# A conditioned transformer block with causal attention and a gated MLP

A Trainium2 kernel in Tile, and a series of changes to it. Each change is traced through the code, then its result is given.

The input is cut into 16 blocks of 512 tokens, two for each of the 8 batch rows. A main generator, `linear`, walks the step lists in `plan` (loads, projections, MLP parts), while `attend` emits the attention of one block after another, and planned clocks in `now`, `written` and `left` choose which thread emits next. Most projections are built from seven block products in `strassen`, whose last two products run in a side thread, `tail`. TensorE writes PSUM tiles, VectorE, ScalarE and GpSimd do the elementwise work, and DMAs move weights, rows and results. Tile supplies the semaphores and slots, and gates such as `("free for k", n)`, held at `NEVER` until `attend` sets them, decide when a step may be emitted.

## The inputs

The reference program's inputs, by name, type and shape:

~~~text
x: float32 [8, 1024, 512]
cond_1024: float32 [8, 512]
L0_cond_Wqkv: float32 [512, 1536]
L0_cond_Wproj: float32 [512, 512]
L0_cond_bproj: float32 [512]
L0_cond_W1: float32 [512, 2048]
L0_cond_b1: float32 [2048]
L0_cond_W2: float32 [2048, 512]
L0_cond_b2: float32 [512]
L0_cond_g1: float32 [512]
L0_cond_be1: float32 [512]
L0_cond_g2: float32 [512]
L0_cond_be2: float32 [512]
L0_cond_Wada: float32 [512, 3072]
L0_cond_bada: float32 [3072]
~~~

## The kernel

This version passes the check below. Parts that the changes do not touch are left out, as marked.

~~~python
from contextlib import ExitStack
import concourse.bass as bass
import concourse.tile as tile
from concourse import mybir
from concourse.bass import ts
from concourse.masks import make_causal_mask, make_identity
from concourse._compat import with_exitstack
F32 = mybir.dt.float32
BF16 = mybir.dt.bfloat16
AF = mybir.ActivationFunctionType
ALU = mybir.AluOpType
AX = mybir.AxisListType
PSUM = bass.MemoryType.PSUM
H = 16
EPS = 1e-5
MASKED = -1e30
@with_exitstack
def kernel_body(
    ctx: ExitStack,
    tc: tile.TileContext,
    x: bass.AP,
    cond: bass.AP,
# ... lines 23 to 36 left out
):
    nc = tc.nc
    B, T, D = x.shape
    HD = W1.shape[1]
    P = 128
    hd = D // H
    scale = float(hd) ** -0.5
    TB = 512
    NTT = TB // P
    NHALF = T // TB
    NC = D // P
    NF = HD // P
    HPG = P // hd
    NMOD = 6 * NC
    NQ = HD // D
    HB = D // 2
    RING = 9
    const = ctx.enter_context(tc.tile_pool(name="const", bufs=1))
    wp = ctx.enter_context(tc.tile_pool(name="wp", bufs=RING))
    kvp = ctx.enter_context(tc.tile_pool(name="kvp", bufs=3))
    act = ctx.enter_context(tc.tile_pool(name="act", bufs=2))
    xrp = ctx.enter_context(tc.tile_pool(name="xrp", bufs=1))
    pp = ctx.enter_context(tc.tile_pool(name="pp", bufs=1))
    rowp = ctx.enter_context(tc.tile_pool(name="rowp", bufs=1))
    tmp = ctx.enter_context(tc.tile_pool(name="tmp", bufs=2))
    small = ctx.enter_context(tc.tile_pool(name="small", bufs=2))
    kept = ctx.enter_context(tc.tile_pool(name="kept", bufs=1, space=bass.MemoryType.DRAM))
    ps_st = ctx.enter_context(tc.tile_pool(name="ps_st", bufs=1, space=PSUM))
    ps_po = ctx.enter_context(tc.tile_pool(name="ps_po", bufs=1, space=PSUM))
    ps_l = ctx.enter_context(tc.tile_pool(name="ps_l", bufs=1, space=PSUM))
    ctx.enter_context(tc.manual_schedule())
    blocks = [(b, h) for b in range(B) for h in range(NHALF)]
    NB = len(blocks)
# ... lines 70 to 73 left out
    NEVER = float("inf")
    SYNC, PIPE, SWITCH, TABLE = 100, 250, 150, 1283
    COLUMN = 0.84
# ... lines 77 to 85 left out
    def note(engine, ns, reads=(), writes=(), port=False):
        start = max(now[engine], due(reads, writes))
        if port:
            start = max([start] + [b for a, b in pool_spans if a <= start < b])
        end = start + ns
        now[engine] = end
        if engine == "POOL":
            pool_spans.append((start, end))
            del pool_spans[:-16]
        for k in reads:
            left[k] = max(left.get(k, 0.0), end + SYNC)
        for k in writes:
            written[k] = end + SYNC
        return end
    def note_pe(ns, form, reads=(), writes=()):
        now["PE"] = max(now["PE"], due(reads, writes))
        if shape[0] != form:
            shape[0] = form
            now["PE"] += SWITCH
        note("PE", ns, reads)
        spent[0] += ns
        for k in writes:
            written[k] = now["PE"] + PIPE
    def note_act(ns, func, reads=(), writes=()):
        if func is not None and table[0] != func:
            table[0] = func
            ns += TABLE
        note("ACT", ns, reads, writes)
    def exp_table():
        if table[0] != "exp":
            nc.scalar.preload_act_table_set("natural_log_exp_and_others")
    def sooner(reads, writes, dve, act):
        t = due(reads, writes)
        return "DVE" if max(now["DVE"], t) + dve <= max(now["ACT"], t) + act else "ACT"
    margin = [1500]
    def either(out, a, b, op, reads, writes):
        n = 1
        for d in out.shape[1:]:
            n *= d
        on_dve, on_pool = 60 + 1.24 * n, 120 + 2.28 * n
        t = due(reads, writes)
        if max(now["DVE"], t) + on_dve + margin[0] < max(now["POOL"], t) + on_pool:
            nc.vector.tensor_tensor(out, a, b, op)
            note("DVE", on_dve, reads, writes, port=True)
# ... lines 130 to 132 left out
    banks = [ps_l.tile([P, TB], F32, tag=f"l{i}", name=f"bank_{i}") for i in range(3)]
    live = [False] * len(banks)
    BANK = "a bank"
    def bank_at():
        free = [left.get(("l", i), 0.0) for i in range(3) if not live[i]]
        return min(free, default=NEVER)
    def lin_bank():
        i = min(
            (i for i in range(3) if not live[i]),
            key=lambda i: left.get(("l", i), 0.0),
        )
        live[i] = True
        return i
    def copy_out(dst, bank, src, writes=(), last=True):
        key = ("l", bank)
        if sooner([key], writes, 690, 585) == "DVE":
            nc.vector.tensor_copy(dst, src)
            note("DVE", 690, [key], writes)
        else:
            nc.scalar.copy(dst, src)
            note_act(585, None, [key], writes)
        live[bank] = not last
    def combine_out(out, bank, src, other, reads=(), writes=(), op=ALU.add, last=True):
        nc.vector.tensor_tensor(out, src, other, op)
        note("DVE", 690, [("l", bank), *reads], writes)
        live[bank] = not last
    def matmul(ps, lhsT, rhs, start, stop, reads=(), bank=None):
        for j in range(HPG):
            r = slice(j * hd, (j + 1) * hd)
            nc.tensor.matmul(
                ps[r, :], lhsT[:, r], rhs, start=start, stop=stop, skip_group_check=True
            )
        n = 1
        for d in rhs.shape[1:]:
            n *= d
        note_pe(2 * COLUMN * n, "columns", reads, [] if bank is None else [("l", bank)])
    MM = 853
    TR = 108
    def rows_of(w, i, k):
        r0 = (i * NC + k) * P
        return w[r0 : r0 + P, :]
    def quarter(w, i, kh, fh):
        r0, f0 = kh * HB, i * D + fh * HB
        if w is W2:
            r0, f0 = kh * (HD // 2) + i * HB, fh * HB
        return w[r0 : r0 + HB, f0 : f0 + HB].rearrange("(k p) n -> p k n", p=P)
    def mlp_steps(n):
        return [("u", n, i) for i in range(NQ)] + [("d", n, part) for part in range(4)]
    plan = {
        -1: [("mod", 1), ("turn",), ("mod", 0), ("sums", "k", 0), ("at", 0)]
        + [("load_xa", 1), ("sums", "q", 0), ("k", 0), ("norm_a", 1), ("q", 0), ("columns",)]
        + [("sums", "v", 0), ("at", 1), ("v", 0)],
        0: [("load_xa", 2), ("preps",), ("k", 1), ("norm_a", 2), ("gates", "a"), ("q", 1)]
        + [("mod", 4), ("at", 2), ("v", 1), ("mod", 3), ("gates", "m")],
    }
    late = []
    for w in range(1, NB):
        n = w - 1
        m = mlp_steps(n)
        even = blocks[n][1] == 0
        rows_a = [("rows", blocks[n][0], "a")] if even else []
        rows_m = [("rows", blocks[n][0], "m")] if even else []
        own = m[:1] + ([("load_xa", w + 2)] if w + 2 < NB else []) + m[1:3]
        own += [("norm_a", w + 2)] if w + 2 < NB else []
        if w == NB - 1:
            steps = late[:1] + [("load_xr", n)] + rows_a + [("proj", n), ("mt", n)] + late[1:]
            steps += [("v", w)] + rows_m + own + m[3:6]
            late = m[6:]
        else:
            steps = late + [("v", w), ("load_xr", n)] + rows_a + [("proj", n), ("k", w + 1)]
            if w == 1:
                steps = [("load_xr", n)] + rows_a + [("k", w + 1), ("proj", n)]
            steps += [("mt", n), ("q", w + 1)] + rows_m + own
            at = [("at", w + 2)] if w + 2 < NB else []
            if blocks[w][1] == 0:
                late = m[3:4] + at + m[4:]
            else:
                steps += m[3:4] + at + m[4:6]
                late = m[6:]
        plan[w] = steps
    n = NB - 1
    plan[NB] = [("load_xr", n), late[0], ("beside", ("proj", n)), late[1], ("mt", n)] + mlp_steps(n)
    plain_proj = (NB - 2, NB - 1)
    kept_sums = {}
    column_source = {"k": (Wqkv, 1), "q": (Wqkv, 0), "v": (Wqkv, 2)}
    def source_of(step):
        kind = step[0]
        if kind == "u":
            return W1, step[-1]
        if kind == "proj":
            return Wproj, 0
        return column_source[kind]
    ORDER = ("A11", "A12", "S2", "S1", "S3", "S4", "A22")
    DOWN_ORDER = (("A11", "S1"), ("S4", "A12"), ("S2",), ("S3", "A22"))
    AT = {"A11": (0, 0), "A12": (1, 0), "A22": (1, 1)}
    FULL = {"A11": (0, 0), "A12": (1, 0), "A21": (0, 1), "A22": (1, 1)}
    RAW = ((0, 0), (1, 0), (0, 1), (1, 1))
    GATES = {"a": (2, bproj), "m": (5, None)}
    def raw_step(step):
        return step[0] in ("k", "q", "v") and step[1] == 0
    def pieces_of(step):
# ... lines 234 to 238 left out
        if kind == "gates":
            return [(Wada, GATES[step[1]][0], kh, fh) for kh, fh in RAW]
        if kind == "beside":
            return pieces_of(step[1])
        if kind == "proj" and step[1] not in plain_proj:
            return [(Wproj, 0, *AT[a]) if a in AT else (Wproj, 0, a) for a in ORDER]
        if kind == "proj":
            return [(Wproj, 0, k) for k in range(NC)]
        if kind == "d":
# ... lines 248 to 259 left out
        return []
    order = [at for w in range(-1, NB + 1) for step in plan[w] for at in pieces_of(step)]
    costs = {"at": 16 * TR, "mt": 16 * TR, "gates": 4 * MM, "mod": 4 * MM}
    costs["at"] = 0
    costs.update({kind: 14 * MM for kind in ("k", "q", "v", "u", "proj")})
    def planned_time(w):
        parts = sum(8 * MM * len(DOWN_ORDER[step[2]]) for step in plan[w] if step[0] == "d")
        return parts + sum(costs.get(step[0], 0) for step in plan[w])
    ring, used, taken = [], set(), [0]
    queue_free = [0.0]
    def fetch(upto=NEVER):
        while len(ring) < min(len(order), upto) and (len(ring) < RING or len(ring) - RING in used):
# ... lines 272 to 276 left out
            w = wp.tile([P, D], F32, tag="w", name=f"w_{i}")
# ... lines 278 to 285 left out
    def take(count):
        i = taken[0]
        taken[0] += count
        return list(range(i, taken[0]))
    def piece(i):
        fetch()
        assert len(ring) > i
        return ring[i]
    def release(*indices):
        used.update(indices)
        fetch()
    def halves(i):
        return piece(i).rearrange("p (k n) -> p k n", n=HB)
    cond_sb = tmp.tile([P, TB], F32, tag="y", name="cond_sb")[:B, :]
    nc.sync.dma_start(cond_sb, cond)
    SQ = 32
    def is_turned(key):
        return key[0] == "a" and int(key[1:]) >= 4
    def row_tile(name):
        return tmp.tile([P, NTT, D], F32, tag="hat", name=name, bufs=1)
# ... lines 306 to 321 left out
    for i in (1, 0):
        ada[i] = act.tile([P, NC, TB], F32, tag="hT", name=f"ada_{i}", bufs=NQ)
# ... lines 324 to 328 left out
    cond_act = tmp.tile([P, TB], F32, tag="top", name="cond_act", bufs=1)[:B, :]
# ... lines 330 to 334 left out
    for some in row_sets:
        count = sum(n for _, n in some)
        rows = tmp.tile([P, TB], F32, tag="y", name=f"rows_{first_row}")[:count, :P]
# ... lines 338 to 347 left out
    ident = const.tile([P, P], F32, tag="ident", name="ident")
    make_identity(nc, ident)
    condT = const.tile([P, NC, hd], F32, tag="condT", name="condT")
    nc.gpsimd.memset(condT, 0.0)
    eps = const.tile([P, 1], F32, tag="eps", name="eps")
    nc.gpsimd.memset(eps, EPS)
    mask = const.tile([P, 2 * P], F32, tag="mask", name="mask")
    for i in range(2):
        make_causal_mask(nc, mask[:, ts(i, P)], MASKED)
    ones = const.tile([P, P], F32, tag="ones", name="ones")
    nc.gpsimd.memset(ones, 1.0)
    minus_ones = const.tile([P, P], BF16, tag="minus_ones", name="minus_ones")
    nc.gpsimd.memset(minus_ones, -1.0)
    mcols = const.tile([P, NTT, P], BF16, tag="mcols", name="mcols")
# ... lines 362 to 366 left out
    cols = const.tile([P, first_row], F32, tag="cols", name="cols")
# ... lines 368 to 376 left out
    NORMS = {1: ("a", O_G1, O_BE1, 0), 4: ("m", O_G2, O_BE2, 3)}
    def modulation(i):
# ... lines 379 to 398 left out
        flat = small.tile([P, P], F32, tag="flat", name=f"flat_{i}", bufs=1)
# ... lines 400 to 407 left out
        if i in NORMS:
            name, o_g, o_b, shift_at = NORMS[i]
            gain = const.tile([P, NC, B], F32, tag=f"gain{name}", name=f"gain{name}")
            shift = const.tile([P, NC, B], F32, tag=f"shift{name}", name=f"shift{name}")
            grown = small.tile([P, NC, B], F32, tag="grown", name=f"grown_{name}")
# ... lines 413 to 421 left out
    def half(i, size):
        return slice(i * size, (i + 1) * size)
    def spread(o):
        return cols[:, o : o + NC].unsqueeze(2).to_broadcast([P, NC, B])
    gate_rows = {}
    kept_rows = {}
    def gates(kind):
# ... lines 429 to 431 left out
        b_gate = tmp.tile([P, D], F32, tag="y", name=f"b_gate_{kind}")[:B, :]
        nc.sync.dma_start(b_gate, bada[i * D : (i + 1) * D].unsqueeze(0).to_broadcast([B, D]))
        if bias is not None:
            b_out = tmp.tile([P, D], F32, tag="y", name=f"b_out_{kind}")[:B, :]
# ... lines 436 to 455 left out
        for name, row in made:
            kept_rows[name] = kept.tile([B, D], F32, tag=f"kept_{name}", name=f"kept_{name}")
            nc.sync.dma_start(kept_rows[name], row)
    def gate_broadcasts(b, kind):
        for name in [name for name in (f"g{kind}", f"gb{kind}") if name in kept_rows]:
            row = rowp.tile([P, D], F32, tag=f"row{name}", name=f"row_{name}_{b}")
            nc.sync.dma_start(row, kept_rows[name][b : b + 1, :].to_broadcast([P, D]))
            gate_rows[name] = row
    jobs = []
    def add_job(job, reads, first=False):
        at = sum(1 for other in jobs if other[2]) if first else len(jobs)
        jobs.insert(at, (job, reads, first))
    def run_jobs(everything=False):
        while jobs and (
            everything or (now["DVE"] <= now["PE"] and due(jobs[0][1]) <= now["PE"])
        ):
            jobs.pop(0)[0]()
# ... lines 473 to 481 left out
    def run_pool_jobs(everything=False):
        while pool_jobs and (
            everything or (now["POOL"] <= now["PE"] and due(pool_jobs[0][1]) <= now["PE"])
        ):
            pool_jobs.pop(0)[0]()
    excursions = []
    alone = [True]
    def excursion(job, reads, first=False):
        if alone[0]:
            job()
        else:
            excursions.insert(0 if first else len(excursions), (job, reads))
    def run_excursions(limit=None):
        n = len(excursions) if limit is None else min(limit, len(excursions))
        for _ in range(n):
            excursions.pop(0)[0]()
    def hurry():
        while jobs and due(jobs[0][1]) <= now["PE"] + 500:
            jobs.pop(0)[0]()
        while excursions and due(excursions[0][1]) <= now["PE"] + 500:
            excursions.pop(0)[0]()
    hats, last_rows = {}, []
    def normalize(tiles, key, sources):
        for t in range(NTT):
            written["hat", key, t] = NEVER
        mv = small.tile([P, NTT, 2], F32, tag="mv", name=f"mv_{key}")
        rstd = small.tile([P, NTT], F32, tag="rstd", name=f"rstd_{key}")
        offset = small.tile([P, NTT], F32, tag="offset", name=f"offset_{key}")
        got = []
        def statistics(t):
            st = small.tile([P, nc.vector.BN_STATS_DIM], F32, tag="st", name=f"st_{key}_{t}")
# ... lines 513 to 543 left out
    def normalize_tile(xt, key, t, source):
        mv = small.tile([P, 2], F32, tag="mv1", name=f"mv_{key}_{t}")
        rstd = small.tile([P, 1], F32, tag="rstd1", name=f"rstd_{key}_{t}")
        offset = small.tile([P, 1], F32, tag="offset1", name=f"offset_{key}_{t}")
        st = small.tile([P, nc.vector.BN_STATS_DIM], F32, tag="st", name=f"st_{key}_{t}")
# ... lines 549 to 567 left out
    def turn_first():
        st = ps_st.tile([P, HPG, TB], F32, tag="st", name="st_turned")
# ... lines 570 to 575 left out
    def turn_rows(key, tiles, xm):
        squares = xm.rearrange("p c (j r) -> p (c j) r", r=P)
        there = kept.tile([D, TB], F32, tag=f"turned_{int(key[1:]) % 2}", name=f"turned_{key}")
# ... lines 579 to 588 left out
        def put(a):
            nc.sync.dma_start(
                there[:, ts(a, P)].rearrange("(k r) n -> r k n", r=SQ),
                squares[a * SQ : (a + 1) * SQ, :, :],
            )
        def get():
            nc.sync.dma_start(xm, there.rearrange("(c p) n -> p c n", p=P))
            written["spread", key] = queue_free[0] + 5000
# ... lines 597 to 599 left out
    def modulated(key, gain, shift, b, guards):
# ... lines 601 to 605 left out
        xm = act.tile([P, NC, TB], F32, tag="xm", name=f"xm_{key}")
        sums = act.tile([P, 3, 2, HB], F32, tag="t", name=f"t_{key}")
# ... lines 608 to 624 left out
        for c in range(NC):
# ... lines 626 to 629 left out
            elif turned is None:
# ... lines 631 to 633 left out
                for t in range(NTT):
                    if t:
                        yield [("hat", key, t)], []
                    nc.tensor.transpose(banks[bank][:, ts(t, P)], got[t][:, ts(c, P)], ident)
                    note_pe(TR, "whole", [("hat", key, t)], [("l", bank)])
                from_ps, held = banks[bank], ("l", bank)
# ... lines 640 to 644 left out
            if on_dve:
                nc.vector.tensor_scalar(
                    xm[:, c, :], from_ps, gain[:, c, b : b + 1], shift[:, c, b : b + 1],
                    ALU.mult, ALU.add,
                )
                note("DVE", cost, [held], writes, port=rows_turned)
# ... lines 651 to 669 left out
    def accumulate(pairs, reads=(), close=True):
        yield reads, [BANK]
        bank = lin_bank()
        for i, (lhsT, rhs) in enumerate(pairs):
            if i:
                yield [], []
            matmul(banks[bank], lhsT, rhs, i == 0, close and i == len(pairs) - 1, reads, bank)
        return bank
    qTs, kTs, vs = {}, {}, {}
    projected, valued = set(), set()
    xm_of, hTs, hidden = {}, {}, set()
    SUMS = (("S1", "A21", "A22", ALU.add), ("S2", "S1", "A11", ALU.subtract),
            ("S3", "A11", "A21", ALU.subtract), ("S4", "A12", "S2", ALU.subtract))
    LABEL = {id(Wqkv): "qkv", id(W1): "up", id(W2): "down", id(Wproj): "proj"}
    def keep(w, i, a, piece):
        at = kept.tile([P, D], F32, tag=f"kept_{LABEL[id(w)]}_{i}_{a}", name=f"kept_{LABEL[id(w)]}_{i}_{a}")
        kept_sums[id(w), i, a] = at
        nc.sync.dma_start(at, piece)
    def weight_sums(step, part):
        w, i = source_of(step)
        stage = act.tile([P, NC, TB], F32, tag="hT", name=f"sums_{step[0]}_{i}", bufs=NQ)
# ... lines 691 to 698 left out
    IN_PLACE = (("A22", "A21", "A22", ALU.add, "S1"), ("A21", "A11", "A21", ALU.subtract, "S3"),
                ("A11", "A22", "A11", ALU.subtract, "S2"), ("A12", "A12", "A11", ALU.subtract, "S4"))
    def preparation():
        todo = [(Wproj, 0)] + [(w, i) for w in (W1, W2) for i in range(NQ)]
        loaded = []
        def load(w, i):
            stage = act.tile([P, NC, TB], F32, tag="hT", name=f"prep_{LABEL[id(w)]}_{i}", bufs=NQ)
            got = {}
            for j, kf in enumerate(RAW):
                a = next(a for a in ("A11", "A12", "A21", "A22") if FULL[a] == kf)
                got[a] = stage[:, j, :]
                nc.sync.dma_start(got[a].rearrange("p (k n) -> p k n", n=HB), quarter(w, i, *kf))
            loaded.append((w, i, got, now["PE"] + 12000))
        load(*todo.pop(0))
        while loaded:
# ... lines 714 to 736 left out
    def sum_weights(step):
        at = take(4)
        part = {kf: halves(j) for kf, j in zip(RAW, at)}
        w = weight_sums(step, part)
        w.update({a: part[kf] for a, kf in AT.items()})
        summed[step] = at, w
    tail_key = [None]
    def strassen(step, x, dest, target, row, done, put=None, after={}):
# ... lines 745 to 778 left out
        def blocks_of(bank):
            return banks[bank].rearrange("p (i n) -> p i n", n=HB)
        def place(f, t, bank, other=None, reads=(), last=True):
            if put is not None:
                put(f, t, bank, blocks_of(bank), other, reads, last)
            elif other is None:
                copy_out(dest(f, t), bank, blocks_of(bank), [target], last=last)
            else:
                combine_out(dest(f, t), bank, blocks_of(bank), other, reads, [target], last=last)
        def partial(kind):
            return tmp.tile([P, 2, HB], F32, tag=kind, name=f"{kind}_{name}", bufs=1)
# ... lines 790 to 793 left out
        before = tail_key[0]
        early = written.get(before, 0.0) == NEVER
        if early:
            a = yield from product("A12", "B21", a)
            place(0, 0, a)
        b = yield from product("S2", "T2")
        if written.get(before, 0.0) == NEVER:
            yield [before], []
        u2 = partial("u2")
# ... lines 803 to 812 left out
        def tail():
            yield from product("S4", "B22", c)
            place(0, 1, c, u2, [k2])
            yield from product("A22", "T4", d)
            place(1, 0, d, u2, [k2])
            if raw:
                release(*at)
            written[key] = 0.0
            done()
        written[key] = NEVER
        tail_key[0] = key
        start(tail())
    def project_T(step, store, pool, tag, done):
        n = step[1]
        dst = pool.tile([P, NC, TB], F32, tag=tag, name=f"{tag}_{n}")
        store[n] = dst
        yield from strassen(
            step,
            f"a{n}",
            lambda f, t: dst[:, half(f, 2), half(t, HB)],
            (tag, n),
            False,
            done,
        )
    def project_v(step):
        n = step[1]
        yield [("free for v", n)], []
        def valued_now():
            valued.add(n)
            written["v done", n] = 0.0
        v = kvp.tile([P, NTT, D], F32, tag="v", name=f"v_{n}", bufs=2)
        vs[n] = v
        yield from strassen(
            step,
            f"a{n}",
            lambda f, t: v[:, half(t, 2), half(f, HB)],
            ("v", n),
            True,
            valued_now,
        )
    residual, stored = {}, {}
    y_count, y_keys = [0], {}
    def y_key(kind, new=False):
        if kind not in y_keys or new:
            y_keys[kind] = ("y", y_count[0] % 2)
            y_count[0] += 1
        return y_keys[kind]
    LANDING = 10000
    def add_to(xt, other, reads, writes, op=ALU.add):
        either(xt, xt, other, op, [*reads, *writes], writes)
    def half_sums(n, t):
# ... lines 864 to 878 left out
        if t == "T2":
            part[t] = tmp.tile([P, 2, HB], F32, tag="t2", name=f"t2_{n}", bufs=1)
# ... lines 881 to 884 left out
    def project_half(n):
# ... lines 886 to 894 left out
        def put(f, t, bank, ps, other, reads, last):
            c = half(f, HB)
            y = tmp.tile([P, 2, HB], F32, tag="y", name=f"y_{n}_{f}_{t}", bufs=2)
# ... lines 898 to 905 left out
        def done():
            run_pool_jobs(True)
            normalize([residual[n][:, t, :] for t in range(NTT)], f"m{n}", [("xr", n, t) for t in range(NTT)])
            written["normal", n] = 0.0
        after = {"B11": lambda: half_sums(n, "T3"), "B21": lambda: half_sums(n, "T4")}
        yield from strassen(("proj", n), f"p{n}", None, None, True, done, put, after)
    def project_out(n):
# ... lines 913 to 921 left out
        def begin(t):
            bank = yield from accumulate(
                [(attT[:, c, ts(t, P)], piece(at[c])) for c in range(NC - 1)], [("att", n)], False
            )
            begun.append(bank)
        for t, xt in enumerate(tiles):
# ... lines 928 to 940 left out
            y = tmp.tile([P, D], F32, tag="y", name=f"y_{n}_{t}", bufs=2)
# ... lines 942 to 959 left out
    def up(step):
# ... lines 961 to 969 left out
        def finished():
            if q == NQ - 1:
                written["m used", n] = 0.0
            excursion(gelu, [("h", n, q)], first=True)
# ... lines 974 to 976 left out
        hT = act.tile([P, NC, TB], F32, tag="hT", name=f"hT_{n}_{q}", bufs=NQ)
# ... lines 978 to 999 left out
    def down(n, part):
# ... lines 1001 to 1035 left out
        def last_product(u3, next_pieces):
# ... lines 1037 to 1045 left out
            for m in range(2):
# ... lines 1047 to 1058 left out
                y = tmp.tile([P, HB], F32, tag="y", name=f"y_last_{m}")
# ... lines 1060 to 1066 left out
        def stage(kind, tag, bufs=1):
            return tmp.tile([P, 2, HB], F32, tag=tag, name=f"{kind}_d_{n}", bufs=bufs)
        def key(kind):
            return {"u1": "p1", "u3": "p1", "u5": "u4", "u2": "u2"}.get(kind) or y_key(kind)
# ... lines 1071 to 1081 left out
        elif part == 1:
# ... lines 1083 to 1090 left out
            y_key("y11", True)
            combine_out(y, bank, ps, got["u1"], [key("u1")], [key("y11")])
            combine(nc.gpsimd, "B21", "B21", "B22")
            settle(n, 0, 0, y, key("y11"))
        elif part == 2:
            bank, ps = yield from product("B22")
            u2 = got["u2"] = stage("u2", "u2")
            combine_out(u2, bank, ps, got["u1"], [key("u1")], [key("u2")])
            v3 = got["v3"]
            add_to(v3, u2, [key("u2")], [key("v3")])
            settle(n, 0, 1, v3, key("v3"))
            add_to(u2, b2_rows[:, 1:, :].to_broadcast([P, 2, HB]), [], [key("u2")])
        else:
            u2, u5 = got["u2"], got["u5"]
            bank, ps = yield from product("B11")
            u3 = stage("u3", "p1")
            combine_out(u3, bank, ps, u2, [key("u2")], [key("u3")])
            add_to(u5, u3, [key("u3")], [key("u5")])
            settle(n, 1, 1, u5, key("u5"))
            store(n, 1)
            if n == NB - 1:
                yield from last_product(u3, next_pieces=[next(at) for _ in range(NQ)])
                return
            bank, ps = yield from product("B21")
            y = stage("y21", "y", 2)
            y_key("y21", True)
            combine_out(y, bank, ps, u3, [key("u3")], [key("y21")])
            settle(n, 1, 0, y, key("y21"))
            store(n, 0)
            for q in range(NQ):
                hTs.pop((n, q))
    def perform(step):
        kind = step[0]
        if kind == "mod":
            yield from modulation(step[1])
        elif kind == "columns":
            parameter_columns()
        elif kind == "turn":
            yield from turn_first()
        elif kind == "gates":
            yield from gates(step[1])
        elif kind == "load_xa":
            x_pre[step[1]] = load_x(step[1])
            written["x", f"a{step[1]}"] = now["PE"] + 6000
        elif kind == "load_xr":
            n = step[1]
            b, h = blocks[n]
            if n == NB - 2:
                xr = kvp.tile([P, NTT, D], F32, tag="kT", name=f"xr_{n}")
            else:
                xr = xrp.tile([P, NTT, D], F32, tag="xr", name=f"xr_{n}")
            residual[n] = xr
            for t in range(NTT):
                r0 = h * TB + t * P
                nc.sync.dma_start(xr[:, t, :], x[b, r0 : r0 + P, :])
                landed = max(now["PE"], stored.get(n, 0.0)) + LANDING + 700 * t
                written["xr", n, t] = landed
        elif kind == "norm_a":
            key = f"a{step[1]}"
            normalize(x_pre.pop(step[1]), key, [("x", key)] * NTT)
        elif kind == "at":
            n = step[1]
            guards = [("m used", n - 3)] if n > 2 else [("v done", 0)] if n == 2 else []
            start(modulated(f"a{n}", *columns_of["a"], blocks[n][0], guards))
        elif kind == "beside":
            start(perform(step[1]))
        elif kind == "sums":
            sum_weights(step[1:])
        elif kind == "mt":
            n = step[1]
            guards = [("v done", n + 1)]
            start(modulated(f"m{n}", *columns_of["m"], blocks[n][0], guards))
        elif kind == "k":
            yield [("free for k", step[1])], []
            yield from project_T(step, kTs, kvp, "kT", lambda: None)
        elif kind == "q":
            yield from project_T(step, qTs, act, "qT", lambda: projected.add(step[1]))
        elif kind == "v":
            yield from project_v(step)
        elif kind == "preps":
            prepared[0] = [preparation(), 0.0]
            written["prepared up"] = written["prepared"] = NEVER
        elif kind == "rows":
            gate_broadcasts(*step[1:])
        elif kind == "proj":
            n = step[1]
            written["hat", f"m{n}", 0] = NEVER
            yield from (project_out if n in plain_proj else project_half)(n)
        elif kind == "u":
            yield from up(step)
        elif kind == "d":
            yield from down(*step[1:])
    def linear(windows):
        for w in windows:
            for step in plan[w]:
                yield from perform(step)
    main, sides = [None, None], []
# ... lines 1188 to 1195 left out
    def start(it):
        thread = [it, None]
        sides.append(thread)
        advance(thread)
    def wait_of(need):
        reads, writes = need
        t = due(reads, [k for k in writes if k is not BANK])
        if BANK in writes:
            t = max(t, bank_at())
        return max(0.0, t - now["PE"])
    def threads():
        return sides + ([main] if main[0] is not None else [])
    def linear_wait():
        return min((wait_of(thread[1]) for thread in threads()), default=NEVER)
    def work():
        if linear_wait() == NEVER:
            run_jobs(True)
            run_excursions()
            run_transfers(True)
        if linear_wait() == NEVER:
            run_preparation(True)
        assert linear_wait() < NEVER
        before = spent[0]
        advance(min(threads(), key=lambda thread: wait_of(thread[1])))
        done_linear[0] += spent[0] - before
        run_jobs()
# ... lines 1222 to 1224 left out
    def drain():
        while threads():
            work()
    done_linear = [0.0]
    def open_main(windows, rate):
        main[0] = linear(windows)
        stream["due"] = done_linear[0] = 0.0
        stream["rate"] = rate
        advance(main)
    def until(condition):
        while not condition():
            work()
    def step_aside(reads, writes):
        while threads():
            if linear_wait() == NEVER:
                hurry()
            own, other = wait_of((reads, writes)), linear_wait()
            if done_linear[0] < stream["due"]:
                if other > own + 100:
# ... lines 1244 to 1253 left out
    TRIANGLE = [[0], [1, 3], [2]]
# ... lines 1255 to 1270 left out
    def weight_units(n, g):
        h = blocks[n][1]
        whole = [[(k, 0, TB, g)] for k in range(h * NTT)]
        for tri in TRIANGLE:
            parts, at = [], 0
            for i in tri:
                parts.append((h * NTT + i, at, TB - i * P, g))
                at += TB - i * P
            if tri == [2]:
                if g % 2:
                    continue
                parts.append((parts[0][0], at, TB - 2 * P, g + 1))
            whole.append(parts)
        return whole
# ... lines 1285 to 1293 left out
    def keys_of(n, kh):
        return kTs[n - blocks[n][1] + kh]
    def diagonals(parts, sc):
        if parts[-1][4] == parts[0][4]:
            first, span = parts[0][3] - P, len(parts) * P
            return span, sc[:, :, first : first + span]
        return 2 * P, sc.rearrange("p j (a c) -> p j a c", c=2 * P)[:, :, :, P:]
    def scores(n, g, parts):
        h = blocks[n][1]
        for gg in {part[4]: None for part in parts}:
            if (n, gg) not in maxima:
                maxima[n, gg] = small.tile([P, 2, NTT, HPG], F32, tag="mx", name=f"mx_{n}_{gg}")
        reads = [("qT", n), ("kT", n - h + parts[0][1])]
        if (
            linear_wait() > 3000
            and not any(live)
            and wait_of((reads, ["st"])) > wait_of((reads, [BANK])) + 1000
        ):
            scores_by_heads(n, g, parts, reads)
        else:
            scores_at_once(n, g, parts, reads)
        if units[unit_at[0] + 1 :] == [] or units[unit_at[0] + 1][:2] != (n, g):
            split_maxima(n, g, h)
# ... lines 1317 to 1348 left out
    def scores_at_once(n, g, parts, reads):
        h = blocks[n][1]
        step_aside(reads, ["st"])
        sc = ps_st.tile([P, HPG, TB], F32, tag="st", name=f"sc_{n}_{g}_{parts[0][0]}_{parts[0][1]}")
# ... lines 1353 to 1376 left out
    def split_maxima(n, g, h):
# ... lines 1378 to 1381 left out
        rest = small.tile([P, NTT, HPG], F32, tag="rest", name=f"rest_{n}_{g}")
# ... lines 1383 to 1398 left out
    def maxima_rows():
        while rows_due:
# ... lines 1401 to 1411 left out
            row = tmp.tile([P, TB], BF16, tag="mrow", name=f"mrow_{n}_{g}")
# ... lines 1413 to 1419 left out
    def weights_T(n, g, parts):
# ... lines 1421 to 1424 left out
        st = ps_st.tile([P, HPG, TB], F32, tag="st", name=f"st_{n}_{g}_{parts[0][0]}")
# ... lines 1426 to 1451 left out
        pT = pp.tile([P, HPG, TB], F32, tag=f"p{slot}", name=f"pT_{n}_{g}_{parts[0][0]}")
# ... lines 1453 to 1470 left out
    def weigh(n, g, parts, pT, slot, last):
# ... lines 1472 to 1474 left out
        if parts[0][0] == 0:
            outs[n, g] = ps_po.tile([P, TB], F32, tag="o", name=f"po_{n}_{g}")
# ... lines 1477 to 1490 left out
    def finish(n, g):
        run_jobs(True)
        acc, slot = totals.pop((n, g))
        more = unadded if (n, g) == first_end else []
        step_aside([("acc", n, g), *(("p", slot) for *_, slot in more)], [BANK])
        bank = lin_bank()
        terms = [(0, TB, acc, slot)] + [(c0, w, pT, slot) for parts, pT, slot in more for _, c0, w, _ in parts]
        for i, (c0, w, term, held) in enumerate(terms):
            for j in range(HPG):
                r = slice(j * hd, (j + 1) * hd)
                nc.tensor.matmul(
                    banks[bank][r, TB - w :], ones[:, :hd], term[:, j, c0 : c0 + w],
                    start=i == 0, stop=i == len(terms) - 1, skip_group_check=True,
                )
            note_pe(2 * COLUMN * w, "columns", [("acc", n, g), ("p", held)], [("l", bank)])
        free_p.extend([slot, *(held for *_, held in more)])
        top = tmp.tile([P, TB], F32, tag="top", name=f"top_{n}_{g}", bufs=1)
        rec = tmp.tile([P, TB], F32, tag="rec", name=f"rec_{n}_{g}", bufs=1)
        kr = "rec"
        exp_table()
        nc.scalar.activation(rec, banks[bank], AF.Ln)
        note_act(585, "exp", [("l", bank)], [kr])
        live[bank] = False
        nc.scalar.copy(top, outs.pop((n, g)))
        note_act(585, None, ["po"], ["top"])
        def invert(some=slice(0, TB)):
            exp_table()
            nc.scalar.activation(rec[:, some], rec[:, some], AF.Exp, scale=-1.0)
            note_act(170 + 0.84 * (some.stop - some.start), "exp", [kr], [kr])
        if (n, g) == groups[-1]:
            for i in range(NTT):
                some = slice(i * P, (i + 1) * P)
                invert(some)
                nc.vector.tensor_tensor(qTs[n][:, g, some], top[:, some], rec[:, some], ALU.mult)
                note("DVE", 200, [kr, "top"], [("att", n, i)])
            return
        if (n, g) == first_end:
            invert()
            nc.vector.tensor_tensor(qTs[n][:, g, :], top, rec, ALU.mult)
            note("DVE", 700, [kr, "top"], [("att", n)], port=True)
            written["attended", n] = 0.0
            return
        if g == 2 and n not in plain_proj:
            half_sums(n, "T1")
        invert()
        if n == NB - 1 and g == NC - 2:
            nc.vector.tensor_tensor(qTs[n][:, g, :], top, rec, ALU.mult)
            note("DVE", 700, [kr, "top"], [("att", n)], port=True)
        else:
            either(qTs[n][:, g, :], top, rec, ALU.mult, [kr, "top"], [("att", n)])
        if g == NC - 1:
            written["attended", n] = 0.0
    shared = {}
    def add_weights(n, g, parts, pT, slot):
# ... lines 1545 to 1548 left out
        for _, c0, w, _ in parts:
            for j in range(HPG):
                into = acc[:, j, TB - w :]
                keys = [("p", slot)], [("acc", n, g), ("p", first)]
                if j % 2 and (n, g) == groups[-1]:
                    nc.vector.tensor_tensor(into, into, pT[:, j, c0 : c0 + w], ALU.add)
                    note("DVE", 150 + 2 * w, *keys, port=True)
                else:
                    nc.gpsimd.tensor_tensor(into, into, pT[:, j, c0 : c0 + w], ALU.add)
                    note("POOL", 230 + 2.07 * w, *keys)
    def attend():
        previous = None
        for n in range(NB):
            h = blocks[n][1]
            slots = []
            mine = sum(exp_need(parts) for g in range(NC) for parts in weight_units(n, g))
            for g in range(NC):
                nxt = groups.index((n, g)) + 1
                n_slots = len(weight_units(n, g))
                over = n_slots - 1 if g % 2 == 0 else n_slots
                for k in range(n_slots):
                    upto = len(units)
                    if nxt < len(groups):
                        lo, m = first_unit[groups[nxt]], len(score_units(*groups[nxt]))
                        upto = lo + min(m, -(-(k + 2) * m // over))
                        if (n, g) == (0, NC - 1) and k < n_slots - 1:
                            upto = lo + k
                        if k == n_slots - 1 and nxt + 1 < len(groups):
                            upto += max(1, len(score_units(*groups[nxt + 1])) // n_slots)
                    slots.append((g, k, n_slots, upto))
            mine += sum(score_need(*unit) for unit in units[unit_at[0] : slots[-1][3]])
            stream["rate"] = planned_time(n) / mine * (0.7 if n == 0 else 1.0)
            written["free for k", n + 2 if n % 2 else n + 1] = 0.0
            written["free for k", n + 1] = 0.0
            for g, k, n_slots, upto in slots:
                if (n, g) == groups[-1]:
                    margin[0] = -2000
                parts = weight_units(n, g)[k]
                while rows_due and any((n, part[3]) not in m_rows for part in parts):
                    maxima_rows()
                pT, slot = weights_T(n, g, parts)
# ... lines 1590 to 1594 left out
                for i in (n, n + 1) if h == 0 else (n,):
                    written["free for v", i] = 0.0
                if k > 0:
                    add_weights(n, g, [part for part in parts if part[3] == g], pT, slot)
                previous = (n, g, parts, pT, slot, k == n_slots - 1)
                if (n, g, k) == (0, NC - 1, n_slots - 1):
                    next_scores()
                    close(*previous)
                    previous = None
                while unit_at[0] < upto:
                    ns = score_need(*units[unit_at[0]])
                    next_scores()
                    if h == 0:
# ... lines 1608 to 1612 left out
    def close(n, g, parts, pT, slot, last):
        until(lambda: n - blocks[n][1] + parts[-1][0] // NTT in valued)
        own, other = [[part for part in parts if (part[3] == g) == of] for of in (True, False)]
        weigh(n, g, own, pT, slot, last)
        if other:
            shared[n, g + 1] = other, pT, slot
        elif parts[0][0] > 0 and (n, g) != first_end:
            free_p.append(slot)
        if parts[0][0] == 0:
# ... lines 1622 to 1625 left out
                add_weights(n, g, more, pT, slot)
                if (n, g) != first_end:
                    free_p.append(slot)
        if last:
            finish(n, g)
    def next_scores():
        until(lambda: units[unit_at[0]][0] in projected)
        scores(*units[unit_at[0]])
        unit_at[0] += 1
    def pace(ns):
        stream["due"] += ns * stream["rate"]
    def exp_need(parts):
        used = parts[-1][1] + parts[-1][2]
        return 600 + 900 * used / TB
    def score_need(n, g, parts):
        ns = 300 + sum(100 + 2100 * w / TB for _, _, _, w, _ in parts)
        return ns + (150 + 550 * len(parts) if parts[0][1] == blocks[n][1] else 0)
    needs = sum(exp_need(parts) for n in range(NB) for g in range(NC) for parts in weight_units(n, g))
    needs += sum(score_need(*unit) for unit in units)
    for n in range(NB):
        written["attended", n] = NEVER
        written["v done", n] = NEVER
        written["m used", n] = NEVER
        if n > 1:
            written["free for v", n] = NEVER
        if n > 2:
            written["free for k", n] = NEVER
    for t in range(NTT):
        written["att", NB - 1, t] = NEVER
    ident_b = const.tile([P, P], BF16, tag="ident_b", name="ident_b")
    nc.vector.tensor_copy(ident_b, ident)
# ... lines 1657 to 1659 left out
    b2_rows = const.tile([P, 2, HB], F32, tag="b2_rows", name="b2_rows")
    nc.scalar.dma_start(b2_rows.rearrange("p a n -> p (a n)"), b2.unsqueeze(0).to_broadcast([P, D]))
    nc.gpsimd.tensor_tensor(b2_rows[:, 1, :], b2_rows[:, 1, :], b2_rows[:, 0, :], ALU.subtract)
    until(lambda: 0 in projected)
    for _ in range(len(TRIANGLE)):
        next_scores()
    maxima_rows()
    next_scores()
    until(lambda: main[0] is None)
    alone[0] = False
    open_main(range(NB + 1), 1.0)
    open_unit = attend()
    alone[0] = True
    margin[0] = 0
    run_excursions()
    run_jobs(True)
    written["attended", NB - 1] = 0.0
    close(*open_unit)
    run_jobs(True)
    drain()
_INS = [
# ... lines 1681 to 1696 left out
_OUTS = [((8, 1024, 512), "float32")]
def kernel(**inputs):
# ... lines 1699 to 1705 left out
    for name in _INS:
        a = _np.ascontiguousarray(inputs[name])
        arrays[f"in_{name}_dram"] = a
        args.append(
            nc.dram_tensor(
# ... lines 1711 to 1713 left out
    for i, (shape, dtype) in enumerate(_OUTS):
        dt = _mybir.dt.from_np(_np.dtype(dtype))
        args.append(nc.dram_tensor(f"out_{i}_dram", shape, dt, kind="ExternalOutput").ap())
# ... lines 1717 to 1722 left out
~~~

## The check

Each version is built for the chip and then run in the instruction-level simulator with its race detector on. The run must end, and the outputs must be finite and agree with the reference within bounds. A version can fail by a data race (a PSUM bank conflict among them), a semaphore race, a deadlock, NaN or inf, wrong values, a read of memory that it has not written, or a refusal by the build. The simulator fills memory that was never written with NaN and refuses most reads of bytes that still belong to an earlier tile. Tile gives a tile its slot at its first write; tiles of one tag take their slots in the order in which the code first writes them, while other ready work may be reordered; a deadlock over slots is found when the kernel is built.

## Change 1, to the kernel above

~~~diff
--- before.py
+++ after.py
@@ -185,33 +185,36 @@
         0: [("load_xa", 2), ("preps",), ("k", 1), ("norm_a", 2), ("gates", "a"), ("q", 1)]
         + [("mod", 4), ("at", 2), ("v", 1), ("mod", 3), ("gates", "m")],
     }
-    late = []
+    late, downs = [], []
     for w in range(1, NB):
         n = w - 1
         m = mlp_steps(n)
         even = blocks[n][1] == 0
         rows_a = [("rows", blocks[n][0], "a")] if even else []
         rows_m = [("rows", blocks[n][0], "m")] if even else []
-        own = m[:1] + ([("load_xa", w + 2)] if w + 2 < NB else []) + m[1:3]
-        own += [("norm_a", w + 2)] if w + 2 < NB else []
+        at = [("at", w + 2)] if w + 2 < NB else []
+        ups = m[:1] + ([("load_xa", w + 2)] if w + 2 < NB else []) + m[1:3]
+        ups += ([("norm_a", w + 2)] if w + 2 < NB else []) + m[3:4] + at
+        head = rows_a + [("load_xr", n)]
+        if w == 1:
+            steps = head + [("k", w + 1), ("proj", n), ("mt", n), ("q", w + 1)]
+        elif w == 2:
+            steps = downs[2:] + [("v", w)] + head + [("proj", n), ("mt", n), ("q", w + 1), ("k", w + 1)]
+        elif w < NB - 1:
+            steps = late + head + [("v", w), ("proj", n), ("mt", n)] + downs + [("q", w + 1), ("k", w + 1)]
+        else:
+            steps = late + head + [("v", w), ("proj", n), ("mt", n)] + downs
+        cut = m[2] if blocks[w][1] == 0 else None
+        i = ups.index(cut) if cut in ups else len(ups)
+        plan[w] = steps + rows_m + ups[:i]
+        late, downs = ups[i:], m[4:]
+        if w == 1:
+            plan[w] += downs[:2]
         if w == NB - 1:
-            steps = late[:1] + [("load_xr", n)] + rows_a + [("proj", n), ("mt", n)] + late[1:]
-            steps += [("v", w)] + rows_m + own + m[3:6]
-            late = m[6:]
-        else:
-            steps = late + [("v", w), ("load_xr", n)] + rows_a + [("proj", n), ("k", w + 1)]
-            if w == 1:
-                steps = [("load_xr", n)] + rows_a + [("k", w + 1), ("proj", n)]
-            steps += [("mt", n), ("q", w + 1)] + rows_m + own
-            at = [("at", w + 2)] if w + 2 < NB else []
-            if blocks[w][1] == 0:
-                late = m[3:4] + at + m[4:]
-            else:
-                steps += m[3:4] + at + m[4:6]
-                late = m[6:]
-        plan[w] = steps
+            plan[w] += late + downs[:2]
+            downs = downs[2:]
     n = NB - 1
-    plan[NB] = [("load_xr", n), late[0], ("beside", ("proj", n)), late[1], ("mt", n)] + mlp_steps(n)
+    plan[NB] = [("load_xr", n), downs[0], ("beside", ("proj", n)), downs[1], ("mt", n)] + mlp_steps(n)
     plain_proj = (NB - 2, NB - 1)
     kept_sums = {}
     column_source = {"k": (Wqkv, 1), "q": (Wqkv, 0), "v": (Wqkv, 2)}
@@ -822,9 +825,14 @@
         written[key] = NEVER
         tail_key[0] = key
         start(tail())
+    def key_tag(n):
+        return "odd_kT" if n % 2 else f"even_kT_{n // 2 % 2}"
     def project_T(step, store, pool, tag, done):
         n = step[1]
-        dst = pool.tile([P, NC, TB], F32, tag=tag, name=f"{tag}_{n}")
+        if tag == "kT":
+            dst = pool.tile([P, NC, TB], F32, tag=key_tag(n), name=f"{tag}_{n}", bufs=1)
+        else:
+            dst = pool.tile([P, NC, TB], F32, tag=tag, name=f"{tag}_{n}")
         store[n] = dst
         yield from strassen(
             step,
@@ -1135,15 +1143,17 @@
         elif kind == "load_xr":
             n = step[1]
             b, h = blocks[n]
-            if n == NB - 2:
-                xr = kvp.tile([P, NTT, D], F32, tag="kT", name=f"xr_{n}")
+            if n % 2:
+                yield [("free for xr", n)], []
+                spare = key_tag(min(n + 3, NB))
+                xr = kvp.tile([P, NTT, D], F32, tag=spare, name=f"xr_{n}", bufs=1)
             else:
                 xr = xrp.tile([P, NTT, D], F32, tag="xr", name=f"xr_{n}")
             residual[n] = xr
             for t in range(NTT):
                 r0 = h * TB + t * P
                 nc.sync.dma_start(xr[:, t, :], x[b, r0 : r0 + P, :])
-                landed = max(now["PE"], stored.get(n, 0.0)) + LANDING + 700 * t
+                landed = max(now["PE"], stored.get(n - 1, 0.0)) + LANDING + 700 * t
                 written["xr", n, t] = landed
         elif kind == "norm_a":
             key = f"a{step[1]}"
@@ -1580,6 +1590,7 @@
             stream["rate"] = planned_time(n) / mine * (0.7 if n == 0 else 1.0)
             written["free for k", n + 2 if n % 2 else n + 1] = 0.0
             written["free for k", n + 1] = 0.0
+            written["free for xr", n - 1] = 0.0
             for g, k, n_slots, upto in slots:
                 if (n, g) == groups[-1]:
                     margin[0] = -2000
@@ -1643,6 +1654,7 @@
     needs = sum(exp_need(parts) for n in range(NB) for g in range(NC) for parts in weight_units(n, g))
     needs += sum(score_need(*unit) for unit in units)
     for n in range(NB):
+        written["free for xr", n] = 0.0 if n == NB - 1 else NEVER
         written["attended", n] = NEVER
         written["v done", n] = NEVER
         written["m used", n] = NEVER
~~~

The change reorders the steps in `plan`, gives `kT` tiles three single-slot tags through `key_tag`, and loads odd blocks' `xr` into one of those slots behind a `("free for xr", n)` wait. Two things are to be checked: whether `next_scores`, waiting on `projected`, emits scores only after that block's `kT` is written, and whether every reader of a `kT` slot precedes the `xr` load that reuses it.

In `plan[3]` the new list puts `("q", 4)` before `("k", 4)`. `next_scores` tests only `projected`, and block 4 enters it through `done()` at the end of q's `tail`. While that tail's key is `NEVER`, k's `strassen` stops at `yield [before], []`. k's own tail, which places quarters (0, 1) and (1, 0) of block 4's `kT`, starts only after that wait.

`key_tag(4)` is `even_kT_0`. Its tenants are block 0's `kT`, then block 1's `xr` through `key_tag(min(n + 3, NB))`, then block 4's `kT`. Block 0's keys serve blocks 0 and 1, and `("free for xr", 1)` is set at the top of `attend`'s iteration 2, when their key reads have been emitted. The second place holds.

The first does not. `attend` asks for block 4's scores during block 3. q's `done()` ends the `until`, and `scores`, with h = 0, reads `kTs[4]`. The quarters not yet placed still belong to block 1's `xr`, so residual rows are read as keys.

Verdict: it reads memory that it has not written, or goes out of bounds.

Result: the version read memory that it had not written, or went out of bounds.

~~~text
RuntimeError: Attempt to read data for sbuf tensor kT_4_8140 (id: 639) accessed memory that's potentially conflicting with
  - xr_1_4862 (line 1149, id: 394)
~~~

## Change 2, to the kernel above

~~~diff
--- before.py
+++ after.py
@@ -676,7 +676,7 @@
             matmul(banks[bank], lhsT, rhs, i == 0, close and i == len(pairs) - 1, reads, bank)
         return bank
     qTs, kTs, vs = {}, {}, {}
-    projected, valued = set(), set()
+    projected, keyed, valued = set(), set(), set()
     xm_of, hTs, hidden = {}, {}, set()
     SUMS = (("S1", "A21", "A22", ALU.add), ("S2", "S1", "A11", ALU.subtract),
             ("S3", "A11", "A21", ALU.subtract), ("S4", "A12", "S2", ALU.subtract))
@@ -822,9 +822,14 @@
         written[key] = NEVER
         tail_key[0] = key
         start(tail())
+    def key_tag(n):
+        return "odd_kT" if n % 2 else f"even_kT_{n // 2 % 2}"
     def project_T(step, store, pool, tag, done):
         n = step[1]
-        dst = pool.tile([P, NC, TB], F32, tag=tag, name=f"{tag}_{n}")
+        if tag == "kT":
+            dst = pool.tile([P, NC, TB], F32, tag=key_tag(n), name=f"{tag}_{n}", bufs=1)
+        else:
+            dst = pool.tile([P, NC, TB], F32, tag=tag, name=f"{tag}_{n}")
         store[n] = dst
         yield from strassen(
             step,
@@ -1135,15 +1140,17 @@
         elif kind == "load_xr":
             n = step[1]
             b, h = blocks[n]
-            if n == NB - 2:
-                xr = kvp.tile([P, NTT, D], F32, tag="kT", name=f"xr_{n}")
+            if n % 2:
+                yield [("free for xr", n)], []
+                spare = key_tag(min(n + 3, NB))
+                xr = kvp.tile([P, NTT, D], F32, tag=spare, name=f"xr_{n}", bufs=1)
             else:
                 xr = xrp.tile([P, NTT, D], F32, tag="xr", name=f"xr_{n}")
             residual[n] = xr
             for t in range(NTT):
                 r0 = h * TB + t * P
                 nc.sync.dma_start(xr[:, t, :], x[b, r0 : r0 + P, :])
-                landed = max(now["PE"], stored.get(n, 0.0)) + LANDING + 700 * t
+                landed = max(now["PE"], stored.get(n - 1, 0.0)) + LANDING + 700 * t
                 written["xr", n, t] = landed
         elif kind == "norm_a":
             key = f"a{step[1]}"
@@ -1580,6 +1587,7 @@
             stream["rate"] = planned_time(n) / mine * (0.7 if n == 0 else 1.0)
             written["free for k", n + 2 if n % 2 else n + 1] = 0.0
             written["free for k", n + 1] = 0.0
+            written["free for xr", n - 1] = 0.0
             for g, k, n_slots, upto in slots:
                 if (n, g) == groups[-1]:
                     margin[0] = -2000
~~~

The change gives `kT` tiles three single-slot tags through `key_tag`, loads odd blocks' `xr` into one of those slots, and adds a `("free for xr", n)` wait and an empty set `keyed`. Two things are to be checked: whether each odd `load_xr` is issued after the last read of the `kT` tile in its slot, and whether each `odd_kT` tile is fully read before its successor's first write.

For odd n, `key_tag(min(n + 3, NB))` is an even tag: `even_kT_0` passes from block 0's `kT` to block 1's `xr` to block 4's `kT`. Since `keys_of` returns `kTs[n - blocks[n][1] + kh]`, block n-1's keys serve only blocks n-1 and n. For n up to 13, `("v", n + 1)` stands before `("load_xr", n)`, and `project_v` waits on `("free for v", n + 1)`, held at `NEVER` until `attend`'s iteration n+1. Block n's key reads are emitted by then. Block 15 takes block 13's slot in `plan[16]`, after block 13's d steps in `plan[15]`. Block 14 now loads into the one slot of `xrp` in `plan[15]`, after block 12's d steps, which end in `plan[14]`. In turn, block 1's d steps, in `late`, open `plan[3]` ahead of `("k", 4)`.

`odd_kT` serves blocks 1, 3, up to 15, and an odd key tile is read only for its own block. For even w, `("k", w + 1)` also follows `("v", w)`, so block w-1's reads come before the next write. Three single slots of 8 KiB replace one tag of three: 24 KiB per partition either way.

Verdict: it passes the check.

Result: the version passed the check.

## Change 3, on top of change 2

~~~diff
--- before.py
+++ after.py
@@ -185,7 +185,7 @@
         0: [("load_xa", 2), ("preps",), ("k", 1), ("norm_a", 2), ("gates", "a"), ("q", 1)]
         + [("mod", 4), ("at", 2), ("v", 1), ("mod", 3), ("gates", "m")],
     }
-    late = []
+    late, downs = [], []
     for w in range(1, NB):
         n = w - 1
         m = mlp_steps(n)
@@ -1169,7 +1169,7 @@
             start(modulated(f"m{n}", *columns_of["m"], blocks[n][0], guards))
         elif kind == "k":
             yield [("free for k", step[1])], []
-            yield from project_T(step, kTs, kvp, "kT", lambda: None)
+            yield from project_T(step, kTs, kvp, "kT", lambda: keyed.add(step[1]))
         elif kind == "q":
             yield from project_T(step, qTs, act, "qT", lambda: projected.add(step[1]))
         elif kind == "v":
@@ -1637,7 +1637,7 @@
         if last:
             finish(n, g)
     def next_scores():
-        until(lambda: units[unit_at[0]][0] in projected)
+        until(lambda: units[unit_at[0]][0] in projected & keyed)
         scores(*units[unit_at[0]])
         unit_at[0] += 1
     def pace(ns):
@@ -1651,6 +1651,7 @@
     needs = sum(exp_need(parts) for n in range(NB) for g in range(NC) for parts in weight_units(n, g))
     needs += sum(score_need(*unit) for unit in units)
     for n in range(NB):
+        written["free for xr", n] = 0.0 if n == NB - 1 else NEVER
         written["attended", n] = NEVER
         written["v done", n] = NEVER
         written["m used", n] = NEVER
~~~

The change fills `keyed` when a `k` projection ends, makes `next_scores` wait on both `projected` and `keyed`, and starts `("free for xr", n)` at `NEVER` except for the last block. Two things are to be checked: whether every block enters `keyed` without needing the scores that wait for it, and whether `attend` releases each odd block's `("free for xr", n)` before other work depends on its `load_xr`.

Each list puts k before q: block 0 in `plan[-1]`, block 1 in `plan[0]`, block w+1 in `plan[w]` for w from 1 to 14. `keyed.add(step[1])` is the `done` of k's tail. Every later `strassen` stops at `yield [before], []` while the preceding tail's key is `NEVER`, so q's tail adds a block to `projected` when `keyed` already has it. `&` binds tighter than `in`, so the test is on the intersection, which equals `projected`. k's gate, `("free for k", w + 1)`, is 0.0 from the top of iteration w, before any slot there asks for block w+1's scores.

`("free for xr", n)` starts at `NEVER` for blocks 0 to 14, and only odd blocks yield on it. The top of iteration 2 sets it for block 1. `("load_xr", 1)` stands behind `("v", 2)`, whose gate `("free for v", 2)` is set later in that iteration. The same indices hold up to block 13 and iteration 14, so the main thread finds each gate already open; block 15 starts at 0.0.

Verdict: it passes the check.

Result: the version passed the check.

## Change 4, on top of change 3

~~~diff
--- before.py
+++ after.py
@@ -192,26 +192,29 @@
         even = blocks[n][1] == 0
         rows_a = [("rows", blocks[n][0], "a")] if even else []
         rows_m = [("rows", blocks[n][0], "m")] if even else []
-        own = m[:1] + ([("load_xa", w + 2)] if w + 2 < NB else []) + m[1:3]
-        own += [("norm_a", w + 2)] if w + 2 < NB else []
+        at = [("at", w + 2)] if w + 2 < NB else []
+        ups = m[:1] + ([("load_xa", w + 2)] if w + 2 < NB else []) + m[1:3]
+        ups += ([("norm_a", w + 2)] if w + 2 < NB else []) + m[3:4] + at
+        head = rows_a + [("load_xr", n)]
+        if w == 1:
+            steps = head + [("k", w + 1), ("proj", n), ("mt", n), ("q", w + 1)]
+        elif w == 2:
+            steps = downs[2:] + [("v", w)] + head + [("proj", n), ("mt", n), ("q", w + 1), ("k", w + 1)]
+        elif w < NB - 1:
+            steps = late + head + [("v", w), ("proj", n), ("mt", n)] + downs + [("q", w + 1), ("k", w + 1)]
+        else:
+            steps = late + head + [("v", w), ("proj", n), ("mt", n)] + downs
+        cut = m[2] if blocks[w][1] == 0 else None
+        i = ups.index(cut) if cut in ups else len(ups)
+        plan[w] = steps + rows_m + ups[:i]
+        late, downs = ups[i:], m[4:]
+        if w == 1:
+            plan[w] += downs[:2]
         if w == NB - 1:
-            steps = late[:1] + [("load_xr", n)] + rows_a + [("proj", n), ("mt", n)] + late[1:]
-            steps += [("v", w)] + rows_m + own + m[3:6]
-            late = m[6:]
-        else:
-            steps = late + [("v", w), ("load_xr", n)] + rows_a + [("proj", n), ("k", w + 1)]
-            if w == 1:
-                steps = [("load_xr", n)] + rows_a + [("k", w + 1), ("proj", n)]
-            steps += [("mt", n), ("q", w + 1)] + rows_m + own
-            at = [("at", w + 2)] if w + 2 < NB else []
-            if blocks[w][1] == 0:
-                late = m[3:4] + at + m[4:]
-            else:
-                steps += m[3:4] + at + m[4:6]
-                late = m[6:]
-        plan[w] = steps
+            plan[w] += late + downs[:2]
+            downs = downs[2:]
     n = NB - 1
-    plan[NB] = [("load_xr", n), late[0], ("beside", ("proj", n)), late[1], ("mt", n)] + mlp_steps(n)
+    plan[NB] = [("load_xr", n), downs[0], ("beside", ("proj", n)), downs[1], ("mt", n)] + mlp_steps(n)
     plain_proj = (NB - 2, NB - 1)
     kept_sums = {}
     column_source = {"k": (Wqkv, 1), "q": (Wqkv, 0), "v": (Wqkv, 2)}
@@ -1150,7 +1153,7 @@
             for t in range(NTT):
                 r0 = h * TB + t * P
                 nc.sync.dma_start(xr[:, t, :], x[b, r0 : r0 + P, :])
-                landed = max(now["PE"], stored.get(n - 1, 0.0)) + LANDING + 700 * t
+                landed = max(now["PE"], stored.get(n, 0.0)) + LANDING + 700 * t
                 written["xr", n, t] = landed
         elif kind == "norm_a":
             key = f"a{step[1]}"
~~~

The change rebuilds `plan` so that `downs` mostly follow the next block's `proj` and `mt`, puts `k` after `q` in most windows, and estimates `landed` from `stored.get(n, 0.0)`. Two things are to be checked: whether each `xr` tile's last use in `downs` precedes the next first write to its slot, and whether the waits on `("free for xr", n)` and `keyed` can always be met in the new order.

Even blocks share the one slot of `xrp`. Block 0's d steps end in `plan[2]` and block 2 loads in `plan[3]`. From then on block n's `downs` stand in `plan[n + 2]` and block n+2 loads in `plan[n + 3]`. Block 1's `xr` sits in `even_kT_0`, and its `downs` stand in `plan[3]` before `("q", 4)` and `("k", 4)`, the next tenant. Block 3's precede `("k", 6)` in `plan[5]`. Block 13's fall in `plan[15]`, and block 15 takes that slot in `plan[16]`. Each last use comes first.

From `plan[4]` to `plan[14]`, an odd `load_xr` stands before `("v", w)` and holds the main thread until the top of iteration w sets `("free for xr", w - 1)`, when block w-1's key reads have been emitted. Iteration w-1 does not need what lies behind it: `("v", w - 1)`, `("q", w)` and `("k", w)` are in `plan[w - 1]`. `("free for k", w + 1)` is open by the top of iteration w, and block w+1's scores are first asked for at the end of group 2. Although q comes first, `keyed` holds the scores for k's tail. `landed` is only a planned time.

Verdict: it passes the check.

Result: the version passed the check.

## Change 5, to the kernel above

~~~diff
--- before.py
+++ after.py
@@ -192,26 +192,29 @@
         even = blocks[n][1] == 0
         rows_a = [("rows", blocks[n][0], "a")] if even else []
         rows_m = [("rows", blocks[n][0], "m")] if even else []
-        own = m[:1] + ([("load_xa", w + 2)] if w + 2 < NB else []) + m[1:3]
-        own += [("norm_a", w + 2)] if w + 2 < NB else []
+        at = [("at", w + 2)] if w + 2 < NB else []
+        ups = m[:1] + ([("load_xa", w + 2)] if w + 2 < NB else []) + m[1:3]
+        ups += ([("norm_a", w + 2)] if w + 2 < NB else []) + m[3:4] + at
+        head = rows_a + [("load_xr", n)]
+        if w == 1:
+            steps = head + [("k", w + 1), ("proj", n), ("mt", n), ("q", w + 1)]
+        elif w == 2:
+            steps = downs[2:] + [("v", w)] + head + [("proj", n), ("mt", n), ("q", w + 1), ("k", w + 1)]
+        elif w < NB - 1:
+            steps = late + head + [("v", w), ("proj", n), ("mt", n)] + downs + [("q", w + 1), ("k", w + 1)]
+        else:
+            steps = late + head + [("v", w), ("proj", n), ("mt", n)] + downs
+        cut = m[2] if blocks[w][1] == 0 else None
+        i = ups.index(cut) if cut in ups else len(ups)
+        plan[w] = steps + rows_m + ups[:i]
+        late, downs = ups[i:], m[4:]
+        if w == 1:
+            plan[w] += downs[:2]
         if w == NB - 1:
-            steps = late[:1] + [("load_xr", n)] + rows_a + [("proj", n), ("mt", n)] + late[1:]
-            steps += [("v", w)] + rows_m + own + m[3:6]
-            late = m[6:]
-        else:
-            steps = late + [("v", w), ("load_xr", n)] + rows_a + [("proj", n), ("k", w + 1)]
-            if w == 1:
-                steps = [("load_xr", n)] + rows_a + [("k", w + 1), ("proj", n)]
-            steps += [("mt", n), ("q", w + 1)] + rows_m + own
-            at = [("at", w + 2)] if w + 2 < NB else []
-            if blocks[w][1] == 0:
-                late = m[3:4] + at + m[4:]
-            else:
-                steps += m[3:4] + at + m[4:6]
-                late = m[6:]
-        plan[w] = steps
+            plan[w] += late + downs[:2]
+            downs = downs[2:]
     n = NB - 1
-    plan[NB] = [("load_xr", n), late[0], ("beside", ("proj", n)), late[1], ("mt", n)] + mlp_steps(n)
+    plan[NB] = [("load_xr", n), downs[0], ("beside", ("proj", n)), downs[1], ("mt", n)] + mlp_steps(n)
     plain_proj = (NB - 2, NB - 1)
     kept_sums = {}
     column_source = {"k": (Wqkv, 1), "q": (Wqkv, 0), "v": (Wqkv, 2)}
~~~

The change rebuilds `plan` so that a block's `downs` mostly follow the next block's `load_xr`, `proj` and `mt`, with `k` after `q` in most windows. Two things are to be checked: whether the single `xr` slot of `xrp` is free of its earlier block's readers when the next `load_xr` needs it, and whether `next_scores`, waiting on `projected`, emits scores only after `kT` is written.

`xrp` has `bufs=1`, and `load_xr` puts every block except 14 there under tag `xr`. In `plan[2]`, `downs[2:]` finishes block 0 before `("load_xr", 1)`, so block 1 gets the slot. Its four d steps become `downs` for w = 3, where the list is `late + head + [("v", w), ("proj", n), ("mt", n)] + downs`. `("load_xr", 2)` is in `head`, ahead of all four, and `settle` and `store` for block 1 belong to those steps.

The circle closes on one slot. Block 2's `nc.sync.dma_start(xr[:, t, :], ...)` waits for it. Block 1's `xr` holds it until its last access, in the d steps. The d steps cannot all go first: `project_half` writes two of block 2's `y` tiles ahead of them, into both slots of a tag that `y21`, settled in block 1's last d step, also uses, and these are freed only once they are added to block 2's `xr`. One slot, one holder, one waiter, and none can move.

The second place is faulty too: `("q", 4)` precedes `("k", 4)`, and `projected` alone lets block 4's scores out before k's tail has placed its quarters. That needs a run to show, while the slot deadlock is met during the build.

Verdict: it deadlocks.

Result: the version deadlocked.

~~~text
DeadlockException: Deadlock detected!
Tile xr_2_6498 (needed by I-6499, InstDMACopy from kernel.py::1148) is waiting for a slot of tag 'xr' of pool 'xrp' (bufs=1); all of that tag's slots are held by xr_1_4824.
If the tiles on a line above must be live at the same time, raise bufs= for their tag or give some of them another tag.
  line 1720, in kernel: with _tile.TileContext(nc) as tc:
~~~
